# A change to a kernel

A Trainium2 kernel in raw Bass. Each change is traced through the code before it is run; then its result is given, and at the end why.

## The inputs

From the reference program:

~~~python
kernel_name = 'mk_early_fusion_d1_tok_img512_r4_4524a9'
~~~

The reference program's inputs, by name, type and shape:

~~~text
x: float32 [64, 3, 96, 96]
txt: float32 [64, 128, 128]
L0_tok_W_main: float32 [64, 768]
L0_tok_b_main: float32 [64]
L0_tok_W_sx: float32 [16, 768]
L0_tok_b_sx: float32 [16]
L0_tok_W_sy: float32 [16, 768]
L0_tok_b_sy: float32 [16]
L0_tok_ln_g: float32 [128]
L0_tok_ln_b: float32 [128]
L0_attn_Wqkv: float32 [384, 128]
L0_attn_bqkv: float32 [384]
L0_attn_Wproj: float32 [128, 128]
L0_attn_bproj: float32 [128]
L0_ffn_ln1_g: float32 [128]
L0_ffn_ln1_b: float32 [128]
L0_ffn_wq: float32 [128, 128]
L0_ffn_wk: float32 [128, 128]
L0_ffn_wv: float32 [128, 128]
L0_ffn_wo: float32 [128, 128]
L0_ffn_ln2_g: float32 [128]
L0_ffn_ln2_b: float32 [128]
L0_ffn_wr: float32 [128, 64]
L0_ffn_w1: float32 [64, 128, 512]
L0_ffn_b1: float32 [64, 512]
L0_ffn_w2: float32 [64, 512, 128]
L0_ffn_b2: float32 [64, 128]
~~~

## The kernel

This version passes the check below. Parts that the changes do not touch are left out, as marked.

~~~python
from contextlib import ExitStack
import concourse.bass as bass
from concourse import mybir
F32 = mybir.dt.float32
U32 = mybir.dt.uint32
BF16 = mybir.dt.bfloat16
ALU = mybir.AluOpType
ACT = mybir.ActivationFunctionType
AX = mybir.AxisListType
B = 64
NP = 6
IMG = 36
TXT = 128
N = IMG + TXT
H = 128
HALF = N // 2
NH = 8
HD = H // NH
# ... lines 19 to 24 left out
SCALE = HD ** -0.5
# ... lines 26 to 33 left out
BLOCKS_MAX = (E + (CHOICES - 1) // 128 + 3) // 4 * 4
RING = 4
# ... lines 36 to 39 left out
def program(nc, x, txt, w_tok, b_tok, ln_g, ln_b, moves, ident_d, tri, rope, w_qk0, b_qk0, w_v0, b_v0,
            w_o0, w_qk1, one_row, w_v1, w_o1, g1, be1, g2, be2, w_r, w1, b1, w2, b2, out):
    with ExitStack() as ctx:
        def sb(name, shape, dt=F32):
            return ctx.enter_context(nc.sbuf_tensor(name, shape, dt))
        def sem(name):
            return ctx.enter_context(nc.semaphore(name))
        tokens = nc.dram_tensor("tokens", [B, IMG, H], F32).ap()
        slots_x = nc.dram_tensor("slots_x", [SLOTS + 128, ROW], F32).ap()
        scratch = nc.dram_tensor("scratch", [8, E], F32).ap()
        choice_y = nc.dram_tensor("choice_y", [CHOICES, H], F32).ap()
        ps = ctx.enter_context(nc.psum_tensor("ps", [128, 8, 512], F32))
        ident = sb("ident", [128, 128])
        trif = sb("trif", [HALF, HALF])
        trib = sb("trib", [HALF, HALF], BF16)
        allb = sb("allb", [HALF, HALF], BF16)
        movem = sb("movem", [128, 4, 128])
        wtok = sb("wtok", [128, 6, 128])
        btok = sb("btok", [128, 1])
# ... lines 59 to 69 stand in the diff
        wv1 = sb("wv1", [128, 128])
        wo1 = sb("wo1", [128, 2, H])
        g1c = sb("g1c", [128, 1])
        be1c = sb("be1c", [128, 1])
        g2r = sb("g2r", [HALF, H])
        be2r = sb("be2r", [HALF, H])
        wr = sb("wr", [128, E])
        iota = sb("iota", [HALF, E])
        zeros = sb("zeros", [128, 2 * ROW])
        mhalf = sb("mhalf", [128, 8])
        b1c = sb("b1c", [128, E, FC])
        def two(name, shape, dt=F32):
            return [sb(f"{name}{p}", shape, dt) for p in range(2)]
        hin = two("hin", [HALF, 2, H])
        h1 = two("h1", [HALF, 2, H])
        xin = two("xin", [HALF, 2, H])
        xm = two("xm", [HALF, 2, H])
        xh = two("xh", [HALF, 2, H])
        xh2 = two("xh2", [HALF, 2, H])
        x2 = two("x2", [HALF, 2, 2, ROW])
        ln = range(3)
        stat = [two(f"stat{l}", [HALF, 2, 6]) for l in ln]
# ... lines 92 to 97 stand in the diff
        qk = two("qk", [128, 4, N])
        qkb = two("qkb", [128, 4, N], BF16)
        keys = two("keys", [128, 4, 2, N])
        qm = two("qm", [128, 2, N])
        mx = two("mx", [HALF, 2, NH * 32])
        va = two("va", [HALF, 2, NH, 32])
        big = two("big", [128, FC * CAP])
        pT = [b[0:HALF, :].rearrange("p (s h n) -> p s h n", s=2, h=NH) for b in big]
        cut = lambda b, o, n: big[b][:, o:o + n]
        ex = [cut(0, i * ROW, ROW) for i in range(RING)]
        eT = [cut(0, 516 + i * 128, 128) for i in range(2)]
        hT = [cut(0, 772 + i * F, F).rearrange("p (f c) -> p f c", f=FC) for i in range(2)]
        w1c = [k[:, :, :, :].rearrange("p j g n -> p (j g n)")[:, 0:F] for k in keys]
        count64 = cut(0, 1796, BLOCKS_MAX)
        ended = cut(0, 1796 + BLOCKS_MAX, BLOCKS_MAX)
        chunk = cut(0, 1796 + 2 * BLOCKS_MAX, BLOCKS_MAX)[0:1, :]
        ey = [cut(1, i * H, H) for i in range(RING)]
# ... lines 115 to 120 stand in the diff
        oT = two("oT", [128, 2, N])
        lg = two("lg", [HALF, 2, E])
        v8 = two("v8", [HALF, 2, 8])
        i8 = two("i8", [HALF, 2, 8], U32)
        dif = sb("dif", [HALF, 2 * B])
        ix = two("ix", [HALF, 2, 2])
        oh = two("oh", [HALF, 2, 2, E], BF16)
        ohs = two("ohs", [HALF, 2, E], BF16)
        before = two("before", [HALF, 2, E])
        taken = two("taken", [HALF, E])
        sel = two("sel", [HALF, 2, 2, E])
        pos = two("pos", [HALF, 2, 2])
        mnp = two("mnp", [HALF, 2, 2])
        slf = two("slf", [HALF, 2, 2])
        scu = two("scu", [HALF, 2, 2], U32)
        off = two("off", [HALF, 2, 2])
# ... lines 137 to 140 left out
        with ExitStack() as early:
            def sa(name, shape):
                return early.enter_context(nc.sbuf_tensor(name, shape, F32))
# ... lines 144 to 171 left out
        tables_step = sem("tables_step")
# ... lines 173 to 198 left out
        xT_ready = sems("xT_ready")
        qkv_ps = sems("qkv_ps")
        rope_step = sems("rope_step")
# ... lines 202 to 205 left out
        v_ready0 = sems("v_ready0")
        v_ready1 = sems("v_ready1")
# ... lines 208 to 246 left out
        ey_ps = sem("ey_ps")
        ey_ready = sem("ey_ready")
        ey_out = [sem(f"ey_out{p}") for p in range(RING)]
        yl_in = [sem(f"yl_in{p}") for p in range(BUFS)]
        fin_step = sem("fin_step")
        fin_ready = sem("fin_ready")
        fin_out = [sem(f"fin_out{p}") for p in range(BUFS)]
        patch_consts = [
            (ident[:, :], ident_d), (movem[:, :, :], moves.rearrange("s p n -> p s n")),
            (wtok[:, :, :], w_tok.rearrange("(k p) n -> p k n", p=128)), (btok[:, :], b_tok),
# ... lines 257 to 264 stand in the diff
        ]
        def c1(n):
            return n + 1
        def c2(n, a):
            return n * 2 + (a + 1)
        def c4(n, a, s):
            return n * 4 + (2 * a + s + 1)
        def c8(n, a, s, half):
            return n * 8 + (4 * a + 2 * s + half + 1)
        def n2(it, p):
# ... lines 275 to 277 left out
        R = [ps[:, 4 * p:4 * p + 4, :] for p in range(2)]
        def bank(p, b, rows, c0, c1):
            return ps[0:rows, 4 * p + b, c0:c1]
        def schedule(eng, half, tail):
            last = B // 2 - 1
            def pair(n, more=True):
# ... lines 284 to 286 left out
                half((0, 0, n + 1), (1, 1, n), more)
# ... lines 288 to 332 left out
        def _(sp):
# ... lines 334 to 366 left out
            def load_weights(m, b):
                e = bass.ds(m * RING + b, 1)
                done = weights_in[b % 2]
                sp.dma_start(wring[:, b, 0:F], w1[e, :, :].rearrange("o h f -> (o h) f")).then_inc(done, 16)
                sp.dma_start(wring[:, b, F:2 * F].rearrange("p (f h) -> p f h", h=H),
                             w2[e, :, :].rearrange("o (q c) h -> (o q) c h", c=FC)).then_inc(done, 16)
                sp.dma_start(b2r[:, b, :], b2[e, :].broadcast_to([128, H])).then_inc(done, 16)
# ... lines 374 to 381 left out
            with sp.Fori(0, E // RING - 1) as m:
                for b in range(RING):
                    done = sp.value_load(end_u[0:1, bass.ds(m * RING + b, 1)], min_val=3, max_val=BLOCKS_MAX + 2)
                    sp.wait_ge(ey_ready, done)
# ... lines 386 to 401 left out
        def _(pe):
# ... lines 403 to 405 left out
            def patches(m, i):
                def turn_chunk(k):
# ... lines 408 to 412 left out
                    for j in range(NP):
                        ins = pe.transpose(ps[:, 6 * (k % 2) + j // 3, (j % 3) * ROWS:(j % 3 + 1) * ROWS],
# ... lines 415 to 418 left out
                for k in range(6):
# ... lines 420 to 424 left out
                    for g in range(2):
                        ins = pe.matmul(ps[:, 2 + g, 0:288], wtok[:, k, :], xT[k % 2][:, g, :],
                                        start=(k == 0), stop=(k == 5))
                ins.then_inc(emb_ps, 1)
            def tokens_of(m, i, more=True):
                pe.wait_ge(emb_sb, m * 2 + (i + 1) + 1)
                pe.wait_ge(tokT_sb, m * 2 + i + 1)
                for g in range(2):
                    for s, (di, dj) in enumerate([(0, 0), (0, 1), (0, -1), (1, 0), (-1, 0)]):
                        ins = pe.matmul(ps[:, 4 + g, 0:288], ident[:, :] if s == 0 else movem[:, s - 1, :],
                                        gpad[:, 8 * g:8 * g + 8, 1 + di:7 + di, 1 + dj:7 + dj],
                                        start=(s == 0), stop=(s == 4))
                ins.then_inc(tokT_ps, 1)
                pe.wait_ge(tokT_sb, m * 2 + (i + 1) + 1)
                pe.wait_ge(tok_sb, m * 2 + i + 1)
                for q in range(GRP // 2):
                    ins = pe.transpose(ps[0:2 * IMG, 6 + q // 4, (q % 4) * 128:(q % 4 + 1) * 128],
                                       tokT[:, q // 4, (q % 4) * 72:(q % 4 + 1) * 72], ident[:, :])
# ... lines 443 to 449 stand in the diff
                for t in range(2):
                    ins = pe.transpose(bank(p, b, 128, HALF * t, HALF * (t + 1)), src[:, t], ident[0:HALF, 0:HALF])
                ins.then_inc(done, 1)
            def scores(p, a, n, s, half):
                if s == 0:
                    pe.wait_ge(keys_ready[p], c2(n, a))
                    pe.wait_ge(qm_ready[p], c2(n, a))
                else:
                    pe.wait_ge(exp_done[p], c8(n, a, 0, half))
                for g in range(2):
                    for j in (2 * half, 2 * half + 1):
                        ins = pe.matmul(bank(p, j, HALF, g * N, (g + 1) * N), keys[p][:, j, g, s * HALF:(s + 1) * HALF],
                                        qm[p][:, g, :], start=True, stop=True)
                ins.then_inc(st_ps[p], 1)
            def project(p, a, n):
# ... lines 465 to 473 stand in the diff
                if not first(n):
# ... lines 475 to 481 stand in the diff
                    pe.wait_ge(max_done[p], c8(n, a, 0, i))
                elif i == 0:
                    pe.wait_ge(qkb_ready[p], c2(n, a))
                    if a == 1 and not first(n):
                        pe.wait_ge(cnt_read[p], c1(n - 1))
                else:
                    pe.wait_ge((v_ready0, v_ready1)[a][p], c1(n))
                    if a == 1:
                        pe.wait_ge(qk_copied[p], n * 2 + 2)
                for g in range(2):
                    for j in (2 - 2 * i, 3 - 2 * i):
                        r = 32 * j
                        ins = pe.matmul(bank(p, j, HALF, g * N, (g + 1) * N),
                                        qkb[p][r:r + HD, g, s * HALF:(s + 1) * HALF],
                                        qkb[p][r:r + HD, 2 + g, :], start=True, stop=True)
                ins.then_inc(sm_ps[p], 1)
            def max_turn(p, a, n):
                pe.wait_ge(max_done[p], c8(n, a, 1, 1))
                for g in range(2):
                    for s in range(2):
                        ins = pe.transpose(bank(p, 0, 128, g * N + s * HALF, g * N + (s + 1) * HALF),
                                           mx[p][:, s, g * 128:(g + 1) * 128], ident[0:HALF, 0:HALF])
                ins.then_inc(mT_ps[p], 1)
            def weighted(p, a, n):
                pe.wait_ge(exp_done[p], c8(n, a, 1, 1))
                for g in range(2):
                    for s in range(2):
                        for j in range(4):
                            ins = pe.matmul(ps[32 * j:32 * j + 32, 4 * p, g * N:(g + 1) * N], va[p][:, s, 4 * g + j, :],
                                            pT[p][:, s, 2 * j + g, :], start=(s == 0), stop=(s == 1))
                ins.then_inc(o_ps[p], 1)
            def idle_products(p, count):
                for _ in range(count):
                    pe.matmul(bank(p, 3, 128, 0, 512), ident[:, :].bitcast(BF16)[:, 0:128],
                              zeros[:, :].bitcast(BF16)[:, 0:512], start=True, stop=True)
            def out_project(p, a, n):
                pe.wait_ge(oT_ready[p], c2(n, a))
                for t in range(2):
                    for g in range(2):
                        ins = pe.matmul(bank(p, 2, HALF, t * H, (t + 1) * H), oT[p][:, g, t * HALF:(t + 1) * HALF],
                                        (wo0 if a == 0 else wo1)[:, g, :], start=(g == 0), stop=(g == 1))
# ... lines 523 to 526 left out
            def logits(p, n):
                pe.wait_ge(x2T_ready[p], c1(n))
                for t in range(2):
                    ins = pe.matmul(bank(p, 1, HALF, t * E, (t + 1) * E), x2T[p][:, t * HALF:(t + 1) * HALF],
                                    wr[:, :], start=True, stop=True)
                ins.then_inc(lg_ps[p], 1)
            def counts(p, n):
                pe.wait_ge(ohs_ready[p], c1(n))
                o0, o1 = ohs[p][:, 0, :], ohs[p][:, 1, :]
                pe.matmul(bank(p, 2, HALF, 2 * H, 2 * H + E), trib[:, :], o0, start=True, stop=True)
                pe.matmul(bank(p, 2, HALF, 2 * H + E, 2 * H + 2 * E), allb[:, :], o0, start=True, stop=False)
                pe.matmul(bank(p, 2, HALF, 2 * H + E, 2 * H + 2 * E), trib[:, :], o1, start=False, stop=True)
                pe.matmul(bank(p, 2, HALF, 2 * H + 2 * E, 2 * H + 3 * E), allb[:, :], o0, start=True, stop=False)
                pe.matmul(bank(p, 2, HALF, 2 * H + 2 * E, 2 * H + 3 * E), allb[:, :], o1, start=False, stop=True).then_inc(cnt_ps[p], 1)
            def half(light, heavy, more=True):
                lp, la, lnum = light
                if heavy:
                    hp, ha, hn = heavy
                    scores(hp, ha, hn, 0, 0)
                if la == 1:
                    out_project(lp, 0, lnum)
                    if heavy:
# ... lines 549 to 557 left out
                    for s in range(2):
                        for i in range(2):
                            max_scores(lp, 1, lnum, s, i)
                            if heavy and s == 1:
                                idle_products(hp, 1 + 1 * i)
                        if heavy and s == 0:
                            weighted(hp, ha, hn)
                            idle_products(hp, 2)
                        if heavy and ha == 0 and not first(hn) and s == 0:
                            turn_rows(hp, hn - 1)
                else:
                    if more:
# ... lines 570 to 575 left out
                    if more:
                        project(lp, 0, lnum)
                        project_partners(lp, lnum)
                    if heavy:
                        scores(hp, ha, hn, 0, 1)
                        scores(hp, ha, hn, 1, 0)
                    if more:
                        for i in range(2):
                            max_scores(lp, 0, lnum, 0, i)
                    if heavy:
                        scores(hp, ha, hn, 1, 1)
                    if more:
                        for i in range(2):
                            max_scores(lp, 0, lnum, 1, i)
                    if heavy:
# ... lines 591 to 594 left out
                if heavy and ha == 0 and not first(hn) and la == 1:
                    logits(hp, hn - 1)
                if more:
                    max_turn(lp, la, lnum)
                    if heavy:
                        idle_products(hp, 2 if la == 1 else 1)
                if heavy and ha == 0 and not first(hn) and la == 0:
# ... lines 602 to 612 left out
            def block_tables():
                pe.wait_ge(table_step, 6)
                pe.matmul(ps[0:E, 6, 0:1], own[:, E:2 * E], nblk[:, 2:3], start=True, stop=True)
                pe.matmul(ps[0:1, 6, E:2 * E], nblk[:, 2:3], own[:, E:2 * E], start=True, stop=True).then_inc(table_ps, 1)
                pe.wait_ge(table_step, 8)
                pe.matmul(ps[0:1, 6, 0:BLOCKS_MAX], ringw[:, 0:1], ended[0:E, :], start=True, stop=True)
                pe.matmul(ps[0:1, 6, BLOCKS_MAX:2 * BLOCKS_MAX], ringw[:, 1:2], ended[0:E, :], start=True, stop=True)
                pe.matmul(ps[0:1, 7, 0:BLOCKS_MAX], nblk[:, 2:3], ended[0:E, :], start=True, stop=True).then_inc(table_ps, 1)
                pe.wait_ge(table_step, 13)
            block_tables()
            def turn_slots(m, p, look):
                pe.wait_ge(rows_in[p], m * 16 + 16)
                pe.wait_ge(eT_ready, m * 4 + p + 1)
                pe.transpose(ps[:, p % 2, 0:128], ex[p][:, 0:H], ident[:, :]).then_inc(eT_ps, 1)
            def first_product(m, p, look):
                pe.wait_ge(eT_ready, m * 4 + p + 3)
                for f in range(FC):
                    if not (first(m) and p == 0):
                        pe.wait_ge(gelu_done, m * 16 + (4 * p + f - 3) + 1)
                    pe.matmul(ps[:, 2 + f, 0:128], w1c[p % 2][:, f * 128:(f + 1) * 128], eT[p % 2][:, :], start=True, stop=True).then_inc(h_ps, 1)
            def second_product(m, p, b):
                pe.wait_ge(ey_ready, m * 4 + p + 1)
                for f in range(FC):
                    if f == 0:
                        pe.wait_ge(gelu_done, m * 16 + (4 * p + 4) + 1)
                    ins = pe.matmul(ps[:, 6 + p % 2, 0:128], hT[p % 2][:, f, :],
# ... lines 639 to 643 left out
        def _(act):
# ... lines 645 to 648 left out
            with act.Fori(0, 2) as it:
                for i in range(2):
                    act.wait_ge(emb_ps, it * 2 + (i + 1) + 1)
                    act.wait_ge(tokT_ps, it * 2 + i + 1)
                    for j in range(NP):
                        ins = act.activation(gpad[:, :, 1:7, 1 + j],
                                             ps[:, 2 + j // 3, (j % 3) * ROWS:(j % 3 + 1) * ROWS].rearrange("p (b i) -> p b i", i=NP),
                                             ACT.Identity)
                    ins.then_inc(emb_sb, 1)
                    part = CAP // (B // GRP)
                    act.dma_start(slots_x[0:SLOTS, :].rearrange("(e s) h -> e s h", e=E)[
                        :, bass.ds((it * 2 + i) * part, part), :].rearrange("e (s w) h -> e s (w h)", w=2),
                        zeros[0:E, None, :].broadcast_to([E, part // 2, 2 * ROW])).then_inc(slots_zeroed, 16)
                    act.wait_ge(tokT_ps, it * 2 + (i + 1) + 1)
                    act.wait_ge(tok_ps, it * 2 + i + 1)
                    act.activation(tokT[:, :, :], ps[:, 4:6, 0:288], ACT.Identity, bias=btok[:, 0:1]).then_inc(tokT_sb, 1)
            act.dma_start(slots_x[SLOTS:SLOTS + 128, :], zeros[:, 0:ROW]).then_inc(slots_zeroed, 16)
            act.dma_start(slots_x[0:SLOTS, :].rearrange("(e s) h -> e s h", e=E)[:, CAP:STRIDE, :].rearrange(
                "e (s w) h -> e s (w h)", w=2), zeros[0:E, None, :].broadcast_to([E, (STRIDE - CAP) // 2, 2 * ROW])
                ).then_inc(slots_zeroed, 16)
            act.wait_ge(consts_in, 16 * len(consts))
            def exponentials(p, a, n, s, half):
                act.wait_ge(st_ps[p], c8(n, a, s, half))
                act.activation(pT[p][:, s, 4 * half:4 * half + 4, :].rearrange("p (b g) n -> p b (g n)", b=2),
                               R[p][0:HALF, 2 * half:2 * half + 2, 0:2 * N], ACT.Exp, scale=SCALE).then_inc(exp_done[p], 1)
# ... lines 674 to 680 stand in the diff
            def copy_rows(p, n):
                act.wait_ge(x2T_ps[p], c1(n))
                act.activation(x2T[p][:, :], bank(p, 1, 128, 0, N), ACT.Identity).then_inc(x2T_ready[p], 1)
            def copy_logits(p, n):
# ... lines 685 to 690 stand in the diff
                ins.then_inc(keys_ready[p], 1)
            def half(light, heavy, more=True):
                lp, la, lnum = light
                if heavy:
                    hp, ha, hn = heavy
                    exponentials(hp, ha, hn, 0, 0)
                if la == 0 and more:
# ... lines 698 to 703 stand in the diff
                if heavy and la == 1:
                    exponentials(hp, ha, hn, 1, 1)
                if la == 1:
                    act.wait_ge(qkv_ps[lp], lnum * 3 + 3)
                    act.activation(qkb[lp][:, :, :].rearrange("p (b g) n -> p b (g n)", b=2), R[lp][:, 0:2, 0:2 * N],
                                   ACT.Identity).then_inc(qkb_ready[lp], 1)
# ... lines 710 to 718 stand in the diff
                    copy_rows(hp, hn - 1)
                if la == 1:
                    act.wait_ge(qk_copied[lp], lnum * 2 + 2)
                    spread_keys(lp, 1, lnum)
                    if lp == 1:
                        act.dma_start(choice_y.rearrange("(n q r) c -> n q r c", q=HALF, r=8)[bass.ds(lnum, 1)].rearrange(
                            "o q r c -> (o q) r c"), zeros[0:HALF, None, 0:H].broadcast_to([HALF, 8, H])
                        ).then_inc(choices_zeroed, 16)
                elif more:
                    act.wait_ge(qk_roped[lp], c1(lnum))
                    spread_keys(lp, 0, lnum)
                if heavy and ha == 0 and not first(hn) and la == 0:
                    copy_rows(hp, hn - 1)
                if heavy and ha == 0 and not first(hn):
# ... lines 733 to 750 left out
            def hidden(m, p, look):
                for f in range(FC):
# ... lines 753 to 755 left out
                    act.activation(hT[p % 2][:, f, :], ps[:, 2 + f, 0:128], ACT.Gelu_apprx_tanh,
# ... lines 757 to 772 left out
        def _(pool):
# ... lines 774 to 780 left out
            with pool.Fori(0, 4) as it:
                pool.wait_ge(tok_norm, it * 2 + 1)
                settled(pool)
                pool.tensor_scalar(tve[:, :], tmv[:, :, 1], EPS, None, ALU.add).then_inc(tok_step, 1)
# ... lines 785 to 788 left out
                g = lng[:, None, :].broadcast_to([2 * IMG, 8, H])
                b = lnb[:, None, :].broadcast_to([2 * IMG, 8, H])
                pool.tensor_tensor(tok2[:, :, :], tok[:, :, :], g, ALU.mult).then_inc(tok_step, 1)
                pool.wait_ge(tok_step, it * 4 + 3)
                pool.tensor_tensor(tok[:, :, :], tok2[:, :, :], b, ALU.add).then_inc(tok_step, 1)
# ... lines 794 to 799 left out
            def deviations(l, p, n):
                pool.wait_ge(stat_step[l][p], n * 2 + 2)
                settled(pool)
                pool.tensor_scalar(ve[l][p][:, :, 0], mv[l][p][:, :, 1], EPS, None, ALU.add).then_inc(ve_ready[l][p], 1)
# ... lines 804 to 807 left out
            def deviations_twice(p, n):
                pool.wait_ge(stat_step[1][p], n * 2 + 2)
                settled(pool)
                pool.tensor_scalar(ve[1][p][:, :, 1], mv[1][p][:, :, 1], 1.0 + EPS, EPS * EPS, ALU.mult, ALU.add
# ... lines 812 to 815 left out
            def normalize(l, p, n, src, out, done):
                pool.wait_ge(rs_ready[l][p], n * 2 + 2 if l == 1 else c1(n))
                settled(pool)
                for t in range(2):
                    ins = pool.tensor_scalar(out[p][:, t, :], src[p][:, t, :], mv[l][p][:, t, 0:1], rs[l][p][:, t, 0:1],
                                             ALU.subtract, ALU.mult)
                ins.then_inc(done[p], 1)
            def expert_rows(p, n):
                pool.wait_ge(h_ready[p], c2(n, 1))
                pool.tensor_tensor(resid[:, bass.ds(n * 4 + 2 * p, 2), :], h1[p][:, :, :], xm[p][:, :, :], ALU.add
# ... lines 826 to 829 left out
                pool.tensor_tensor(xh2[p][:, :, :], xh2[p][:, :, :], g2r[:, None, :].broadcast_to([HALF, 2, H]),
                                   ALU.mult).then_inc(xh2_step[p], 1)
# ... lines 832 to 834 left out
                pool.tensor_scalar(x2[p][:, :, :, H], x2[p][:, :, :, H], float(4 * N), None, ALU.add)
                pool.wait_ge(xh2_step[p], n * 2 + 2)
                pool.tensor_tensor(x2[p][:, :, :, 0:H], xh2[p][:, :, None, :].broadcast_to([HALF, 2, 2, H]),
                                   be2r[:, None, None, :].broadcast_to([HALF, 2, 2, H]), ALU.add).then_inc(x2_ready[p], 1)
# ... lines 839 to 847 left out
            def half(light, heavy, more=True):
                lp, la, lnum = light
                next_image = heavy and heavy[1] == 1 and not (isinstance(heavy[2], int) and heavy[2] == B // 2 - 1)
                if la == 1:
                    deviations_twice(lp, lnum)
                if la == 1:
                    deviations(1, lp, lnum)
                if next_image:
                    deviations(0, heavy[0], heavy[2] + 1)
                if la == 1:
                    normalize(1, lp, lnum, h1, xin, xin_ready)
                    if not first(lnum):
# ... lines 860 to 866 stand in the diff
                        expert_rows(lp, lnum - 1)
            def tail(n):
                expert_rows(1, n)
                pool.iota(count64[0:E, :], [[1, BLOCKS_MAX]], base=0, channel_multiplier=0,
                          allow_small_or_imprecise_dtypes=True).then_inc(iota_done, 1)
                for p in range(2):
                    scatter(p, n)
            for p in range(2):
                pool.iota(x2[p][:, :, :, H], [[2 * HALF, 2], [1, 2]], base=2 * N * p - 4 * N - int(BIG), channel_multiplier=2,
# ... lines 876 to 882 left out
            def write_rows(m, p):
# ... lines 884 to 886 left out
                pool.tensor_scalar(eu[p][:, :], number[p][:, :], BIG, None, ALU.add).then_inc(number_used, 1)
# ... lines 888 to 897 left out
        @block.vector
        def _(dve):
            for s in (patch_sb, tok_sb, patch_rows):
                dve.sem_inc(s, 1)
            for s in (eT_ready, ey_ready):
                dve.sem_inc(s, 2)
            dve.sem_inc(fin_ready, BUFS)
            dve.memset(zeros[:, :], 0.0)
            dve.memset(gpad[:, :, :, :], 0.0)
# ... lines 907 to 912 stand in the diff
                dve.memset(va[p][:, :, :, HD:32], 1.0)
            dve.memset(dif[:, :], 0.0).then_inc(memset_done, 1)
            def gather_patches(m, i):
                dve.wait_ge(xs_in[i], m * (16 * GRP) + 16 * GRP)
                dve.wait_ge(patch_ps, m * 12 + 6 * i + 1)
                for j in range(NP):
                    ins = dve.tensor_copy(xr[:, j, :].rearrange("p (c w) -> p c w", w=16),
                                          xs[i][:, :, :, 16 * j:16 * j + 16].rearrange("p c y w -> p (c y) w"))
                ins.then_inc(patch_rows, 1)
            def patches(m, i):
                for k in range(6):
# ... lines 924 to 927 left out
                    dve.tensor_copy(xT[k % 2][:, :, :], ps[:, b:b + 2, 0:288]).then_inc(patch_sb, 1)
            def tokens_of(m, i, more=True):
                dve.wait_ge(tok_ps, m * 2 + (i + 1) + 1)
                dve.wait_ge(tok_out, m * 32 + (16 * i + 16))
                dve.tensor_copy(tok[:, :, :].rearrange("p (g q) c -> p g (q c)", g=2), ps[0:2 * IMG, 6:8, :]
# ... lines 933 to 942 left out
                if more:
                    gather_patches(m + 1, i)
                dve.wait_ge(tok_step, m * 8 + (4 * i + 2))
                for q in range(8):
                    ins = dve.tensor_scalar(tok[:, q, :], tok[:, q, :], tmv[:, q, 0:1], trs[:, q:q + 1],
                                            ALU.subtract, ALU.mult)
                ins.then_inc(tok_norm, 1)
            gather_patches(0, 0)
            def first_patches(m, i):
                patches(m, i)
                if first(m) and i == 0:
                    gather_patches(0, 1)
# ... lines 955 to 966 stand in the diff
                    ins = dve.bn_stats(stat[l][p][:, t, :], src[p][:, t, :])
                ins.then_inc(stat_step[l][p], 1)
                dve.wait_ge(stat_step[l][p], n * 2 + 1)
                settled(dve)
                for t in range(2):
                    ins = dve.bn_aggr(mv[l][p][:, t, :], stat[l][p][:, t, :])
                ins.then_inc(stat_step[l][p], 1)
            def normalize(l, p, n, src, c, out, done):
                dve.wait_ge(rs_ready[l][p], n * 2 + 1 if l == 1 else c1(n))
                for t in range(2):
                    ins = dve.tensor_scalar(out[p][:, t, :], src[p][:, t, :], mv[l][p][:, t, 0:1], rs[l][p][:, t, c:c + 1],
                                            ALU.subtract, ALU.mult)
                ins.then_inc(done[p], 1)
            def add_residual(p, a, n):
# ... lines 981 to 986 left out
                dve.tensor_tensor((h1 if a == 0 else xm)[p][:, :, :],
                                  bank(p, 2, HALF, 0, 2 * H).rearrange("p (t c) -> p t c", t=2),
                                  (hin if a == 0 else xin)[p][:, :, :], ALU.add).then_inc(h_ready[p], 1)
                dve.wait_ge(h_ready[p], c2(n, a))
            def maxima(p, a, n, s, i):
                dve.wait_ge(sm_ps[p], c8(n, a, s, i))
                b = 2 - 2 * i
                dve.tensor_reduce(mx[p][:, s, :].rearrange("p (g j r) -> p j g r", g=2, j=4)[:, b:b + 2, :, HD],
                                  R[p][0:HALF, b:b + 2, 0:2 * N].rearrange("p b (g n) -> p b g n", g=2),
                                  AX.X, ALU.max, negate=True).then_inc(max_done[p], 1)
            def top_two(p, n):
# ... lines 998 to 1006 left out
                dve.tensor_tensor(dif[:, bass.ds(n * 4 + 2 * p, 2)], v8[p][:, :, 1], v8[p][:, :, 0], ALU.subtract
                                  ).then_inc(idx_ready[p], 1)
            def one_hot(p, n):
# ... lines 1010 to 1012 left out
                dve.tensor_tensor(oh[p][:, :, :, :].rearrange("p t k e -> p (t k) e"),
                                  iota[:, None, :].broadcast_to([HALF, 4, E]),
                                  ix[p][:, :, :].rearrange("p t k -> p (t k)")[:, :, None].broadcast_to([HALF, 4, E]),
                                  ALU.is_equal).then_inc(top_step[p], 1)
                dve.wait_ge(top_step[p], n * 3 + 3)
                dve.tensor_tensor(ohs[p][:, :, :], oh[p][:, :, 0, :], oh[p][:, :, 1, :], ALU.add).then_inc(ohs_ready[p], 1)
            def read_counts(p, n):
                dve.wait_ge(cnt_ps[p], c1(n))
                dve.wait_ge(taken_ready, n * 2 + (p + 1))
                dve.tensor_tensor(before[p][:, :, :], bank(p, 2, HALF, 2 * H, 2 * H + 2 * E).rearrange("p (t e) -> p t e", t=2),
                                  taken[p][:, None, :].broadcast_to([HALF, 2, E]), ALU.add)
                dve.tensor_tensor(taken[1 - p][:, :], bank(p, 2, HALF, 2 * H + 2 * E, 2 * H + 3 * E), taken[p][:, :], ALU.add
# ... lines 1025 to 1027 left out
            def find_slots(p, n):
                kept = gate[:, bass.ds(n * 8 + 4 * p, 4)]
                dve.tensor_tensor(sel[p][:, :, :, :], before[p][:, :, None, :].broadcast_to([HALF, 2, 2, E]),
                                  oh[p][:, :, :, :], ALU.mult).then_inc(slot_step[p], 1)
                dve.wait_ge(slot_step[p], n * 4 + 1)
                dve.tensor_reduce(pos[p][:, :, :], sel[p][:, :, :, :], AX.X, ALU.add).then_inc(slot_step[p], 1)
# ... lines 1034 to 1037 left out
                dve.scalar_tensor_tensor(slf[p][:, :, :], ix[p][:, :, :], float(STRIDE), mnp[p][:, :, :], ALU.mult, ALU.add)
                dve.tensor_scalar(off[p][:, :, :].rearrange("p t k -> p (t k)"), kept, -BIG, BIG, ALU.mult, ALU.add
# ... lines 1040 to 1043 left out
                dve.tensor_tensor(scu[p][:, :, :], slf[p][:, :, :], off[p][:, :, :], ALU.add).then_inc(scu_ready[p], 1)
            def choice_weights():
                both = gate[:, :].rearrange("p (c k) -> p c k", k=2)
                dve.wait_ge(weight_step, 1)
                dve.tensor_scalar(weight[1], weight[0], 1.0, None, ALU.add).then_inc(weight_step, 1)
# ... lines 1049 to 1051 left out
                dve.tensor_tensor(both[:, :, 0], both[:, :, 0], weight[1], ALU.mult)
                dve.tensor_tensor(weight[0], weight[0], weight[1], ALU.mult).then_inc(weight_step, 1)
                dve.wait_ge(weight_step, 4)
                dve.tensor_tensor(both[:, :, 1], both[:, :, 1], weight[0], ALU.mult).then_inc(gate_done, 1)
                dve.wait_ge(gate_done, 1)
            def denominators(p, a, n):
                dve.wait_ge(o_ps[p], c2(n, a))
                dve.transpose(sums[p][:, :, :].rearrange("p b c -> p (b c)"), bank(p, 0, 128, 0, 32 * BLOCKS)
                              ).then_inc(den_step[p], 1)
            def reciprocals(p, a, n):
                dve.wait_ge(den_step[p], n * 6 + (3 * a + 1))
                dve.reciprocal(inv[p][:, :], sums[p][:, :, HD]).then_inc(den_step[p], 1)
                dve.wait_ge(den_step[p], n * 6 + (3 * a + 2))
                dve.transpose(rc[p][:, :], inv[p][:, :, None].broadcast_to([128, BLOCKS, 32])).then_inc(den_step[p], 1)
            def look_at_image(p, n):
                dve.wait_ge(hin_in[p], n * 48 + 48)
                statistics(0, p, n, hin)
            def normalize_image(p, n):
                normalize(0, p, n, hin, 0, xh, xh_ready)
            def rotate(p, n):
                for m in range(2):
                    dve.wait_ge(qkv_ps[p], n * 3 + (m + 1))
                    dve.tensor_tensor(rt[p][:, 4 * m:4 * m + 4, :].rearrange("p (b g) n -> p b (g n)", b=2),
# ... lines 1075 to 1089 stand in the diff
                                  ALU.mult).then_inc(oT_ready[p], 1)
            def half(light, heavy, more=True):
                lp, la, lnum = light
                next_image = heavy and heavy[1] == 1 and not (isinstance(heavy[2], int) and heavy[2] == B // 2 - 1)
                if la == 1:
                    add_residual(lp, 0, lnum)
                    statistics(1, lp, lnum, h1)
                    if not first(lnum):
                        top_two(lp, lnum - 1)
                    normalize(1, lp, lnum, h1, 1, xh, xh_ready)
                    if not first(lnum):
                        one_hot(lp, lnum - 1)
                    if next_image:
                        look_at_image(heavy[0], heavy[2] + 1)
# ... lines 1104 to 1106 left out
                else:
                    if next_image:
                        look_at_image(heavy[0], heavy[2] + 1)
# ... lines 1110 to 1112 left out
                    if more:
                        rotate(lp, lnum)
                for s in range(2):
                    if more:
                        for i in range(2):
                            maxima(lp, la, lnum, s, i)
                    if s == 0 and next_image:
                        normalize_image(heavy[0], heavy[2] + 1)
                if heavy:
                    denominators(*heavy)
                if more:
                    dve.wait_ge(mT_ps[lp], c2(lnum, la))
                    if la == 0:
                        dve.wait_ge(qk_roped[lp], c1(lnum))
                    dve.tensor_tensor(qm[lp][:, :, :], qk[lp][:, 0:2, :],
                                      bank(lp, 0, 128, 0, 2 * N).rearrange("p (g n) -> p g n", g=2), ALU.add
                                      ).then_inc(qm_ready[lp], 1)
                if heavy:
                    reciprocals(*heavy)
                    weighted_means(*heavy)
# ... lines 1133 to 1147 left out
            def block_tables():
                dve.tensor_tensor(own[:, 0:E], taken[0][0:E, :], ident[0:E, 0:E], ALU.mult)
                dve.tensor_tensor(own[:, E:2 * E], trif[0:E, 0:E], ident[0:E, 0:E], ALU.add)
# ... lines 1151 to 1153 left out
                dve.tensor_reduce(nblk[:, 3:4], ident[0:E, RING - 1:E:RING], AX.X, ALU.add).then_inc(table_step, 1)
                dve.wait_ge(table_step, 1)
                dve.tensor_scalar(ringw[:, 1:2], nblk[:, 3:4], -float(RING), 1.0, ALU.mult, ALU.add)
                dve.tensor_reduce(nblk[:, 0:1], own[:, 0:E], AX.X, ALU.add).then_inc(table_step, 1)
                dve.wait_ge(table_step, 2)
                dve.tensor_scalar(nblk[:, 1:2], nblk[:, 0:1], 1.0 / 128, None, ALU.mult).then_inc(table_step, 1)
# ... lines 1160 to 1163 left out
                dve.tensor_reduce(nblk[:, 3:4], own[:, 0:STEPS - 1], AX.X, ALU.add).then_inc(table_step, 1)
                dve.wait_ge(table_step, 5)
                dve.tensor_scalar(nblk[:, 2:3], nblk[:, 3:4], 1.0, None, ALU.add).then_inc(table_step, 1)
                dve.wait_ge(table_ps, 1)
                dve.tensor_copy(nblk[:, 3:4], ps[0:E, 6, 0:1]).then_inc(table_step, 1)
                dve.tensor_scalar(end_u[:, :], ps[0:1, 6, E:2 * E], 2.0, None, ALU.add)
# ... lines 1170 to 1173 left out
                past, turn_of, begun = ps[0:1, 6, 0:BLOCKS_MAX], ps[0:1, 6, BLOCKS_MAX:2 * BLOCKS_MAX], ps[0:1, 7, 0:BLOCKS_MAX]
                at = lambda table, o: table[:, o:o + BLOCKS_MAX]
                dve.tensor_tensor(chunk, count64[0:1, :], begun, ALU.subtract).then_inc(table_step, 1)
                dve.tensor_scalar(at(expert_u, 3), past, float(E - 1), None, ALU.min)
                dve.tensor_scalar(at(wait_u, 2), past, 1.0, float(E), ALU.add, ALU.min)
# ... lines 1179 to 1181 left out
                dve.tensor_scalar(chunk, chunk, 128.0, float(LASTROW), ALU.mult, ALU.min).then_inc(table_step, 1)
                dve.wait_ge(table_step, 11)
                dve.scalar_tensor_tensor(chunk, past, float(STRIDE), chunk, ALU.mult, ALU.add).then_inc(table_step, 1)
# ... lines 1185 to 1187 left out
            def copy_slots(m, p, look):
# ... lines 1189 to 1194 left out
                dve.tensor_copy(eT[p % 2][:, :], ps[:, p % 2, 0:128]).then_inc(eT_ready, 1)
                dve.wait_ge(number_used, m * RING + (p + 1))
                dve.tensor_copy(number[p][:, :], ex[p][:, H:ROW]).then_inc(number_done, 1)
            def results(m, p, look):
                dve.wait_ge(ey_out[p], m * 16 + 16)
                dve.wait_ge(ey_ps, m * 4 + p + 2)
                dve.tensor_tensor(ey[p][:, :], ps[:, 6 + p % 2, 0:128],
                                  b2r[:, bass.ds(look[1], 1), :].rearrange("p o h -> p (o h)"), ALU.add).then_inc(ey_ready, 1)
# ... lines 1203 to 1209 left out
            with dve.Fori(0, B // 8) as it:
                for p in range(BUFS):
                    dve.wait_ge(yl_in[p], it * 32 + 32)
                    dve.wait_ge(fin_out[p], it * 32 + 32)
                    for t in range(4):
                        ins = dve.scalar_tensor_tensor(tmpd[p][:, t, :], yl[p][:, t, 0, :],
                                                       gate[:, bass.ds(it * 32 + (8 * p + 2 * t), 1)],
                                                       resid[:, bass.ds(it * 16 + (4 * p + t), 1), :].rearrange("p o c -> p (o c)"),
                                                       ALU.mult, ALU.add)
                    ins.then_inc(fin_step, 1)
                    dve.wait_ge(fin_step, it * BUFS + (p + 1))
                    for t in range(4):
                        ins = dve.scalar_tensor_tensor(fin[p][:, t, :], yl[p][:, t, 1, :],
                                                       gate[:, bass.ds(it * 32 + (8 * p + 2 * t + 1), 1)], tmpd[p][:, t, :],
                                                       ALU.mult, ALU.add)
                    ins.then_inc(fin_ready, 1)
def host_layout(i):
    import numpy as np
    f = {k: np.asarray(v) for k, v in i.items()}
    a = {"x": f["x"], "txt": f["txt"]}
    w = np.zeros((3, 16, 16, H), np.float32)
# ... lines 1231 to 1238 left out
    a["b_tok"] = np.concatenate([f["L0_tok_b_main"], f["L0_tok_b_sx"], f["L0_tok_b_sx"], f["L0_tok_b_sy"],
                                 f["L0_tok_b_sy"]])[:, None]
    a["ln_g"], a["ln_b"] = f["L0_tok_ln_g"][None], f["L0_tok_ln_b"][None]
    moves = np.zeros((4, H, H), np.float32)
    for s, (src, dst) in enumerate([(80, 64), (64, 80), (112, 96), (96, 112)]):
        for c in range(16):
            moves[s, src + c, dst + c] = 1
    a["moves"] = moves
    a["ident_d"] = np.eye(128, dtype=np.float32)
    before = np.triu(np.ones((HALF, HALF), np.float32), 1)
    a["tri"] = before
    freqs = np.float32(1.0) / np.float32(10000.0) ** (np.arange(0, HD, 2, dtype=np.float32) / np.float32(HD))
    ang = np.outer(np.arange(N, dtype=np.float32), freqs).astype(np.float32)
    cos, sin = np.cos(ang).T, np.sin(ang).T
    rope = np.zeros((128, 8, N), np.float32)
# ... lines 1254 to 1259 stand in the diff
        wt = wt.reshape(wt.shape[0], NH, HD)
        if other:
            wt = wt.reshape(-1, NH, HD // 2, 2)[..., ::-1].reshape(-1, NH, HD)
        o = np.zeros((wt.shape[0], NH, 32), np.float32)
        o[:, :, :HD] = wt
        return o.reshape(-1, 2, 128)
# ... lines 1266 to 1272 stand in the diff
    a["w_o0"] = heads_in(f["L0_attn_Wproj"].T)
    a["w_o0"][HD, 0] = f["L0_attn_bproj"]
    a["w_qk1"] = np.concatenate([heads(f["L0_ffn_wq"]), heads(f["L0_ffn_wk"])], 1)
    one = np.zeros((128, 1), np.float32)
    one[HD::32] = 1
    a["one_row"] = one
    a["w_v1"], a["w_o1"] = f["L0_ffn_wv"], heads_in(f["L0_ffn_wo"])
    a["g1"], a["be1"] = f["L0_ffn_ln1_g"][:, None], f["L0_ffn_ln1_b"][:, None]
    a["g2"], a["be2"] = f["L0_ffn_ln2_g"][None], f["L0_ffn_ln2_b"][None]
    a["w_r"], a["w1"], a["w2"], a["b2"] = f["L0_ffn_wr"], f["L0_ffn_w1"], f["L0_ffn_w2"], f["L0_ffn_b2"]
    a["b1"] = f["L0_ffn_b1"].reshape(E, 128, FC).transpose(1, 0, 2)
    return {k: np.ascontiguousarray(v) for k, v in a.items()}
_ORDER = ["x", "txt", "w_tok", "b_tok", "ln_g", "ln_b", "moves", "ident_d", "tri", "rope", "w_qk0", "b_qk0",
          "w_v0", "b_v0", "w_o0", "w_qk1", "one_row", "w_v1", "w_o1", "g1", "be1", "g2", "be2", "w_r", "w1", "b1",
# ... lines 1287 to 1299 left out
~~~

## The check

Each version is built for the chip and then run in the instruction-level simulator with its race detector on. The run must end, and the outputs must be finite and agree with the reference within bounds. A version can fail by a data race, a semaphore race, a deadlock, NaN or inf, wrong values, a read of memory that it has not written, or a refusal by the build. The simulator fills memory that was never written with NaN and refuses most reads of bytes that still belong to an earlier tile. The race detector takes semaphore waits and drains, with what follows from them, as order. Queue order serves between TensorE's matmuls and transposes, except in the row-tile case below; on another engine it does not order a compute instruction's write after an earlier compute instruction's read, whatever the distance. It also counts as data races, when nothing orders them, two engines on one PSUM bank and 32-partition quadrant, reads included; two matmuls from different row tiles of one tiling mode into one bank and quadrant; and two Pool instructions in which different Q7 cores both read or both write the same 16 partitions, the cores being counted from each operand's start partition. A wait on an engine's compute instruction covers its earlier compute instructions. Most reads of SBUF or PSUM bytes last written under another tensor's name are refused, padding included.

## Change 1, to the kernel above

~~~diff
--- before.py
+++ after.py
@@ -59,11 +59,8 @@
         lng = sb("lng", [2 * IMG, H])
         lnb = sb("lnb", [2 * IMG, H])
         ropet = sb("ropet", [128, 8, N])
-        bqk0 = sb("bqk0", [128, 8])
-        ropeb = sb("ropeb", [128, 4, N])
         wqk0 = sb("wqk0", [128, 8, 128])
         wv0 = sb("wv0", [128, 128])
-        bv0 = sb("bv0", [HALF, H])
         wo0 = sb("wo0", [128, 2, H])
         wqk1 = sb("wqk1", [128, 4, 128])
         onerow = sb("onerow", [128, 1])
@@ -92,6 +89,7 @@
         mv = [two(f"mv{l}", [HALF, 2, 2]) for l in ln]
         ve = [two(f"ve{l}", [HALF, 2, 2]) for l in ln]
         rs = [two(f"rs{l}", [HALF, 2, 2]) for l in ln]
+        imT = two("imT", [128, N])
         xhT = two("xhT", [128, N])
         x2T = two("x2T", [128, N])
         rt = two("rt", [128, 8, N])
@@ -115,6 +113,8 @@
         b2r = cut(1, RING * H, RING * H).rearrange("p (b h) -> p b h", h=H)
         tab = cut(1, 2 * RING * H, 5 * (BLOCKS_MAX + RING)).rearrange("p (t n) -> p t n", t=5)
         row_u, now_u, soon_u, expert_u, wait_u = (tab[0:1, t, :].bitcast(U32) for t in range(5))
+        lastqk = cut(0, 0, 8 * H)[0:H - 1, :].rearrange("p (g c) -> p g c", g=8)
+        lastv = cut(0, 8 * H, H)[0:H - 1, :]
         sums = two("sums", [128, BLOCKS, 32])
         inv = two("inv", [128, BLOCKS])
         rc = two("rc", [128, 32 * BLOCKS])
@@ -257,8 +257,10 @@
             (lng[:, :], ln_g.broadcast_to([2 * IMG, H])), (lnb[:, :], ln_b.broadcast_to([2 * IMG, H])),
         ]
         consts = [
-            (trif[:, :], tri), (ropet[:, :, :], rope), (bqk0[:, :], b_qk0),
-            (wqk0[:, :, :], w_qk0), (wv0[:, :], w_v0), (bv0[:, :], b_v0.broadcast_to([HALF, H])), (wo0[:, :, :], w_o0),
+            (trif[:, :], tri), (ropet[:, :, :], rope),
+            (wqk0[0:H - 1, :, :], w_qk0[0:H - 1]), (wqk0[H - 1:H, :, :], b_qk0),
+            (lastqk, w_qk0[H - 1:H].broadcast_to([H - 1, 8, H])), (wv0[0:H - 1, :], w_v0[0:H - 1]),
+            (wv0[H - 1:H, :], b_v0), (lastv, w_v0[H - 1:H].broadcast_to([H - 1, H])), (wo0[:, :, :], w_o0),
             (wqk1[:, :, :], w_qk1), (onerow[:, :], one_row), (wv1[:, :], w_v1),
             (wo1[:, :, :], w_o1), (g1c[:, :], g1), (be1c[:, :], be1), (g2r[:, :], g2.broadcast_to([HALF, H])),
             (be2r[:, :], be2.broadcast_to([HALF, H])), (wr[:, :], w_r), (b1c[:, :, :], b1),
@@ -443,7 +445,7 @@
                 ins.then_inc(tok_ps, 1)
             patch_order(pe, patches, tokens_of)
             pe.wait_ge(memset_done, 1)
-            pe.wait_ge(tables_step, 6)
+            pe.wait_ge(tables_step, 2)
             pe.wait_ge(consts_in, 16 * len(consts))
             pe.wait_ge(tok_sb, 4 + 1)
             def turn(p, b, src, done):
@@ -465,9 +467,9 @@
                 pe.wait_ge(xT_ready[p], c2(n, a))
                 for g in range(4):
                     pe.matmul(bank(p, g // 2, 128, (g % 2) * N, (g % 2 + 1) * N), (wqk0 if a == 0 else wqk1)[:, g, :],
-                              xhT[p][:, :], start=True, stop=True)
+                              (imT if a == 0 else xhT)[p][:, :], start=True, stop=True)
                 for t in range(2):
-                    ins = pe.matmul(bank(p, t, HALF, 2 * N, 2 * N + H), xhT[p][:, t * HALF:(t + 1) * HALF],
+                    ins = pe.matmul(bank(p, t, HALF, 2 * N, 2 * N + H), (imT if a == 0 else xhT)[p][:, t * HALF:(t + 1) * HALF],
                                     (wv0 if a == 0 else wv1)[:, :], start=True, stop=True)
                 ins.then_inc(qkv_ps[p], 1)
             def project_partners(p, n):
@@ -475,7 +477,7 @@
                     pe.wait_ge(h_ready[p], c2(n - 1, 1))
                 for g in range(4, 8):
                     ins = pe.matmul(bank(p, g // 2, 128, (g % 2) * N, (g % 2 + 1) * N), wqk0[:, g, :],
-                                    xhT[p][:, :], start=True, stop=True)
+                                    imT[p][:, :], start=True, stop=True)
                 ins.then_inc(qkv_ps[p], 1)
             def max_scores(p, a, n, s, i):
                 if s == 1:
@@ -674,7 +676,7 @@
             def copy_turned(p, a, n):
                 act.wait_ge(xT_ps[p], c2(n, a))
                 if a == 0:
-                    act.activation(xhT[p][:, :], bank(p, 0, 128, 0, N), ACT.Identity).then_inc(xT_ready[p], 1)
+                    act.activation(imT[p][0:H - 1, :], bank(p, 0, H - 1, 0, N), ACT.Identity).then_inc(xT_ready[p], 1)
                 else:
                     act.activation(xhT[p][:, :], bank(p, 0, 128, 0, N), ACT.Identity, bias=be1c[:, 0:1],
                                    scale=g1c[:, 0:1]).then_inc(xT_ready[p], 1)
@@ -685,6 +687,10 @@
                 act.wait_ge(lg_ps[p], c1(n))
                 act.activation(lg[p][:, :, :], bank(p, 1, HALF, 0, 2 * E).rearrange("p (t e) -> p t e", t=2),
                                ACT.Identity).then_inc(lg_ready[p], 1)
+            def copy_values(p, done):
+                act.activation(va[p][:, :, :, 0:HD],
+                               ps[0:HALF, 4 * p:4 * p + 2, 2 * N:2 * N + H].rearrange("p t (h d) -> p t h d", d=HD),
+                               ACT.Identity).then_inc(done[p], 1)
             def spread_keys(p, a, n):
                 for j in range(4):
                     ins = act.activation(keys[p][32 * j:32 * j + 32, j, :, :], qk[p][32 * j:32 * j + 32, 2:4, :], ACT.Identity)
@@ -698,6 +704,10 @@
                     copy_turned(lp, 0, lnum)
                 if heavy:
                     exponentials(hp, ha, hn, 0, 1)
+                if la == 0 and more:
+                    act.wait_ge(rope_step[lp], lnum * 2 + 1)
+                    copy_values(lp, v_ready0)
+                if heavy:
                     exponentials(hp, ha, hn, 1, 0)
                 if la == 1:
                     copy_turned(lp, 1, lnum)
@@ -710,9 +720,7 @@
                     act.activation(qk[lp][:, 0:2, :], bank(lp, 0, 128, 0, 2 * N), ACT.Identity).then_inc(qk_copied[lp], 1)
                     act.activation(qk[lp][:, 2:4, :], bank(lp, 1, 128, 0, 2 * N), ACT.Identity, bias=onerow[:, 0:1]
                                    ).then_inc(qk_copied[lp], 1)
-                    act.activation(va[lp][:, :, :, 0:HD],
-                                   ps[0:HALF, 4 * lp:4 * lp + 2, 2 * N:2 * N + H].rearrange("p t (h d) -> p t h d", d=HD),
-                                   ACT.Identity).then_inc(v_ready1[lp], 1)
+                    copy_values(lp, v_ready1)
                 if heavy and la == 0:
                     exponentials(hp, ha, hn, 1, 1)
                 if heavy and ha == 0 and not first(hn) and la == 1:
@@ -860,7 +868,7 @@
                         scatter(lp, lnum - 1)
                 else:
                     if more:
-                        pool.wait_ge(rope_step[lp], lnum * 3 + 3)
+                        pool.wait_ge(rope_step[lp], lnum * 2 + 2)
                         pool.tensor_tensor(qk[lp][:, :, :], rt[lp][:, 0:4, :], rt[lp][:, 4:8, :], ALU.add
                                            ).then_inc(qk_roped[lp], 1)
                     if not first(lnum):
@@ -907,6 +915,7 @@
             dve.memset(allb[:, :], 1.0)
             dve.memset(taken[0][:, :], 0.0).then_inc(taken_ready, 1)
             for p in range(2):
+                dve.memset(imT[p][:, :], 1.0)
                 dve.memset(bank(p, 0, 128, 2 * N, 32 * BLOCKS), 1.0)
                 dve.memset(keys[p][:, :, :, :], 0.0)
                 dve.memset(mx[p][:, :, :], 0.0)
@@ -955,12 +964,8 @@
             patch_order(dve, first_patches, tokens_of)
             dve.wait_ge(consts_in, 16 * len(consts))
             dve.tensor_copy(trib[:, :], trif[:, :]).then_inc(tables_step, 1)
-            for g in range(4):
-                dve.tensor_scalar(ropeb[:, g, :], ropet[:, g, :], bqk0[:, g:g + 1], None, ALU.mult)
-                dve.tensor_scalar(rt[0][:, g, :], ropet[:, 4 + g, :], bqk0[:, 4 + g:5 + g], onerow[:, 0:1] if g >= 2 else 0.0,
-                                  ALU.mult, ALU.add).then_inc(tables_step, 1)
-            dve.wait_ge(tables_step, 5)
-            dve.tensor_tensor(ropeb[:, :, :], ropeb[:, :, :], rt[0][:, 0:4, :], ALU.add).then_inc(tables_step, 1)
+            dve.tensor_tensor(wqk0[0:H - 1, :, :], wqk0[0:H - 1, :, :], lastqk, ALU.subtract)
+            dve.tensor_tensor(wv0[0:H - 1, :], wv0[0:H - 1, :], lastv, ALU.subtract).then_inc(tables_step, 1)
             dve.wait_ge(iota_done, 1)
             def statistics(l, p, n, src):
                 for t in range(2):
@@ -1075,15 +1080,8 @@
                                       R[p][:, 2 * m:2 * m + 2, 0:2 * N],
                                       ropet[:, 4 * m:4 * m + 4, :].rearrange("p (b g) n -> p b (g n)", b=2), ALU.mult
                                       ).then_inc(rope_step[p], 1)
-                    if m == 0:
-                        dve.wait_ge(rope_step[p], n * 3 + 1)
-                        dve.tensor_tensor(rt[p][:, 0:4, :], rt[p][:, 0:4, :], ropeb[:, :, :], ALU.add).then_inc(rope_step[p], 1)
-                dve.wait_ge(rope_step[p], n * 3 + 3)
+                dve.wait_ge(rope_step[p], n * 2 + 2)
                 dve.tensor_tensor(qkb[p][:, :, :], rt[p][:, 0:4, :], rt[p][:, 4:8, :], ALU.add).then_inc(qkb_ready[p], 1)
-                dve.tensor_tensor(va[p][:, :, :, 0:HD],
-                                  ps[0:HALF, 4 * p:4 * p + 2, 2 * N:2 * N + H].rearrange("p t (h d) -> p t h d", d=HD),
-                                  bv0[:, :].rearrange("p (h d) -> p h d", d=HD)[:, None, :, :].broadcast_to([HALF, 2, NH, HD]),
-                                  ALU.add).then_inc(v_ready0[p], 1)
             def weighted_means(p, a, n):
                 dve.wait_ge(den_step[p], n * 6 + (3 * a + 3))
                 dve.tensor_tensor(oT[p][:, :, :].rearrange("p g n -> p (g n)"), bank(p, 0, 128, 0, 2 * N), rc[p][:, 0:2 * N],
@@ -1254,6 +1252,7 @@
     for j in range(4):
         for d in range(HD):
             rope[32 * j + d, 0:4] = cos[d // 2]
+            rope[32 * j + HD, 0:4] = 1
             rope[32 * j + d, 4:8] = sin[d // 2] if d % 2 else -sin[d // 2]
     a["rope"] = rope
     def heads(wt, other=False):
@@ -1266,7 +1265,8 @@
     wq, wk, wv = (f["L0_attn_Wqkv"][n * H:(n + 1) * H].T for n in range(3))
     bq, bk, bv = (f["L0_attn_bqkv"][n * H:(n + 1) * H] for n in range(3))
     a["w_qk0"] = np.concatenate([heads(wq), heads(wk), heads(wq, True), heads(wk, True)], 1)
-    a["b_qk0"] = np.concatenate([heads(bq[None]), heads(bk[None]), heads(bq[None], True), heads(bk[None], True)], 1)[0].T
+    a["b_qk0"] = np.concatenate([heads(bq[None]), heads(bk[None]), heads(bq[None], True), heads(bk[None], True)], 1)
+    a["b_qk0"][0, 2:4, HD::32] = 1
     a["w_v0"], a["b_v0"] = wv, bv[None]
     def heads_in(wt):
         return heads(wt.T).transpose(2, 1, 0)
~~~

### Trace

Step 1. The hunks, in order.
- Allocation: `bqk0`, `ropeb`, `bv0` go; `imT` is added (two [128, N] fp32).
- `lastqk` and `lastv` are views of `big0`, columns 0:1024 and 1024:1152, partitions 0:127.
- `consts`: biases land in row 127 of `wqk0` and `wv0`; row 127 of each weight is broadcast into `lastqk`/`lastv`.
- PE: `tables_step` target 6 becomes 2; the a = 0 projections read `imT`.
- ACT: `copy_turned` at a = 0 writes `imT[p][0:H - 1, :]`; `copy_values` now serves both attentions.
- Pool and DVE: `rope_step` goes from 3 to 2 per image; DVE loses the `ropeb` add and the `va` write, and gains the `imT` memset and two subtracts.
- Host: `rope` gets ones at rows 32j+16; `b_qk0` becomes a row, with ones in groups 2:4.

Step 2. Space: per partition 32 + 2624 + 512 = 3168 bytes leave and 2·656 = 1312 arrive. Usage shrinks. `big` must hold 1152 columns; `ended` already starts beyond 1796, so the views fit.

Step 3. Is the algebra right? The a = 0 input is `xh`, (hin − mean)·rs with no gain, so its 128 features sum to zero up to rounding. Hence x127 = −Σ x_k for k < 127, and Σ x_k W_k = Σ_{k<127} x_k (W_k − W_127). The subtract builds rows 0:126 that way, row 127 holds the bias, and `imT` row 127 holds 1. `copy_turned` formerly applied no scale or bias at a = 0, so no gain is lost. The per-token rs does not disturb the zero sum, and the error is fp32 rounding times a weight.

Step 4. Does the key's constant row survive? Formerly `onerow` was added through `ropeb` for g ≥ 2. Now column 16 of each 32-wide head has zero weights (zero minus zero) and bias 1 in groups 2 and 3. The projection gives 1, `rope[32 * j + HD, 0:4] = 1` keeps it, and the sine entry there is 0, so the key row is 1. For groups 0 and 1 the bias there is 0, so the query row is 0, and `qm` then adds the negated maximum. Rotation of q + b is linear, so cos·(q+b) + sin·(q'+b') equals the old sum. The values match.

Step 5. Shapes. `heads(bq[None])` is (1, 2, 128); four along axis 1 give (1, 8, 128), matching `wqk0[H - 1:H, :, :]`. `a["b_qk0"][0, 2:4, HD::32]` names columns 16, 48, 80, 112. The broadcast of `w_qk0[H - 1:H]` to [127, 8, 128] matches `lastqk`. A DMA source may repeat. A DMA of 127 partitions may use one engine, yet its semaphore still rises by 16. The target `16 * len(consts)` follows the list; the issuing lines are left out.

Step 6. Who writes `big0` before DVE reads `lastqk`? The const DMAs do, under the same tensor, and `dve.wait_ge(consts_in, ...)` stands ahead. Could ACT's first `exponentials` overwrite it through `pT[0]` during the subtract? That waits on `st_ps`, which comes from PE after `pe.wait_ge(tables_step, 2)`. The second increment is on the `wv0` subtract, and a wait on it covers the `wqk0` subtract. There are two increments in all, one from the `trib` copy, so 2 is exact and reachable. No printed early line touches `big`. The operands are all in SBUF from partition 0, so the quadrant rule the Trainium skill gives for two SBUF inputs of a Vector instruction is met.

Step 7. `imT` row 127: `dve.memset(imT[p][:, :], 1.0)` precedes the `dif` memset that raises `memset_done`, on which PE waits. ACT's first write of rows 0:126 waits `xT_ps`, sent by PE after that wait, so the memset cannot land late. PE reads after `xT_ready`. For image n+1, ACT's write waits on a transpose that PE issues after `project_partners` of image n; the wait covers those earlier matmuls. `xhT` now serves only a = 1, written in full. This is closed by `act.wait_ge(xT_ps[p], c2(n, a))`.

Step 8. `rope_step` counts. Image 0: m = 0 gives 1, m = 1 gives 2; ACT waits 1, Pool and DVE wait 2. Image 5: 11 and 12; the waits are 11 and 12. Image 31: 63 and 64. Only DVE increments it, in order. The removed increment has no printed wait left behind.

Step 9. Can ACT's read of `va`'s source collide in PSUM? `copy_values` reads banks 4p and 4p+1, columns 328:456. The value matmuls end with `project`, and `rope_step` ≥ 2n+1 follows `qkv_ps` ≥ 3n+1. DVE's m = 0 read of banks 0 and 1 is complete at that count. Its m = 1 read is of banks 2 and 3, and `project_partners` writes bank g // 2 = 2, 3. The next PE write to banks 0, 1 is `max_scores` with i = 1, which waits `v_ready0`, now raised by this very copy. With i = 0 it writes banks 2, 3 after `qkb_ready`, which follows m = 1. DVE's `maxima` touches banks 0, 1 only after that i = 1 product. Heavy-image work sits on the other four banks. No collision appears.

Step 10. `va` overwrite: ACT's write for image n could meet PE's `weighted(p, 1, n-1)`. PE issues `project(p, 0, n)` later, `qkv_ps` covers the earlier product, and DVE's `rope_step` carries it to ACT. `weighted(p, 0, n)` waits `v_ready0` earlier in PE order, and `exp_done` too. The ones in columns HD:32 stay.

Step 11. Deadlock: ACT now stalls on `rope_step` before heavy `exponentials(1, 0)`. That needs DVE's m = 0, needing `project`, needing `xT_ready` from `copy_turned`, which ACT issued earlier. PE issues `project` before `scores(0, 1)` and `scores(1, 0)`, so `project` does not need the stalled exponential. ACT's preceding `exponentials(0, 1)` needs `scores(0, 1)`, whose s = 0 waits are `keys_ready` and `qm_ready`, from the earlier half. `project_partners` before it needs `h_ready` of image n−1, a DVE step. Then `max_scores` i = 1 waits the copy, and `scores(1, 1)` comes after; ACT's `exponentials(1, 1)` is later still. DVE's lines just before `rotate` in this half are left out, as are PE lines 570 to 575; the printed chain has no cycle. With `more` false, both ACT and DVE skip the pair.

Step 12. `rt` reuse: DVE's write for n+1 follows its own wait on `qk_roped` of n, so Pool's read is over. In the old tables `rt[0]` was scratch before the loop; that is gone, and each rotation writes all eight groups before any read.

Step 13. Weighing. No fault was met. The riskiest new access is ACT's PSUM read in `copy_values` beside DVE's rotation; `act.wait_ge(rope_step[lp], lnum * 2 + 1)` closes its start, and PE's `v_ready0` wait its end. What remains open is the left-out code around DVE's `rotate` and the const loader. The forecast is a pass.

Verdict before the run: it passes the check (chance of passing: 88 in 100).

### Result

The version passed the check. It also gave the right result on a Trainium2 chip.

## Why change 1 passed

A near version failed with a data race:

~~~text
PsumBankConflict: PSUM bank conflict (core 0): Activation READ(ps) and the earlier DVE READ(ps) both use PSUM bank 0, partitions 0-31, and nothing orders them: the earlier instruction is DVE instruction #179 and engine Activation is only synchronized with DVE instructions through #176.
Prior Instruction I-4113 : DVE TensorTensor wait:S[qkv_ps0]>=1 out=[dt.float32@rt0_set:[[1312, 128], [1, 656]]] in=[dt.float32@ps_set:[[4096, 128], [512, 2], [1, 328]], dt.float32@ropet_set:[[1312, 128], [1, 656]]] op=AluOpType.mult  update:S[rope_step0]++1
[cut]
~~~

From that version to this one:

~~~diff
--- before.py
+++ after.py
@@ -706,5 +706,5 @@
                     exponentials(hp, ha, hn, 0, 1)
                 if la == 0 and more:
-                    act.wait_ge(qkv_ps[lp], lnum * 3 + 1)
+                    act.wait_ge(rope_step[lp], lnum * 2 + 1)
                     copy_values(lp, v_ready0)
                 if heavy:
~~~

The easiest place to break was the value copy, which moved from DVE to ACT. `copy_values` reads banks 4p and 4p+1. `rotate` at m = 0 reads the same two banks through `R[p][:, 2 * m:2 * m + 2, 0:2 * N]`, and both become ready at the same `qkv_ps` count. While both reads were on DVE, no two engines met there.

`act.wait_ge(rope_step[lp], lnum * 2 + 1)` holds ACT until the m = 0 multiply has completed: its increment makes the count 2n+1. The end is held on PE, whose i = 1 product writes banks 0 and 1 only after `v_ready0`.

The near version waited on `qkv_ps[lp], lnum * 3 + 1` instead. Its message names a DVE TensorTensor with `wait:S[qkv_ps0]>=1` and `update:S[rope_step0]++1`, reading `ps` against `ropet`: the m = 0 multiply. The Activation read carries no id, but likely is `copy_values`. ACT was ordered with DVE only through #176, and the multiply is #179.

The deciding rule is in the message, the check's text and the Trainium skill's PSUM page: two engines on one bank and 32-partition quadrant conflict, reads included. That page measured ScalarE and VectorE reads colliding on trn2. The near version on a chip: not run.

The trace in hindsight. The forecast was right. Step 9 decided it: it placed ACT's read after the m = 0 multiply and before the i = 1 product, and the near version fails on exactly the first of these. Recounted: 3168 bytes out and 1312 in; `rope_step` 11 and 12 at image 5, 63 and 64 at image 31; columns 328:456. Step 11 rested partly on left-out PE and DVE lines, and step 5 on the unseen code that issues the consts; the pass settles both for the simulator. The separate chip run gave the right result, which supports the weight fold of steps 3 and 4.

To carry over. When a PSUM read moves from one engine to another, check which other engine reads the same bank and quadrant after the same producer, and that one of the two reads is ordered after the other's completion and not only after the producer's.
